# A change to a kernel

A Trainium2 kernel in raw Bass. Each change is traced through the code before it is run; then its result is given, and at the end why.

## The inputs

From the reference program:

~~~python
kernel_name = 'mk_conv_attn_hybrid_d4_conv_nchw128_r4_6cc230'
~~~

The reference program's inputs, by name, type and shape:

~~~text
x: float32 [32, 32, 16, 16]
L0_conv_g: float32 [32]
L0_conv_w_qkv: float32 [384, 32]
L0_conv_mem_kv: float32 [2, 4, 32, 4]
L0_conv_w_out: float32 [32, 128]
L0_conv_b_out: float32 [32]
L1_conv_weight_comp: float32 [32, 169]
L1_conv_kpe: float32 [1, 1, 51, 51]
L2_attn_v_matrix: float32 [4, 8, 1, 32, 32]
L2_attn_q_matrix: float32 [4, 8, 1, 32, 32]
L2_ffn_router_w: float32 [32, 8]
L2_ffn_router_b: float32 [8]
L2_ffn_expert_w: float32 [8, 32, 32]
L2_ffn_expert_b: float32 [8, 32]
L3_attn_Wq: float32 [32, 32]
L3_attn_bq: float32 [32]
L3_attn_Wk: float32 [32, 32]
L3_attn_bk: float32 [32]
L3_attn_Wv: float32 [32, 32]
L3_attn_bv: float32 [32]
L3_attn_Wu: float32 [32, 64]
L3_attn_bu: float32 [64]
L3_attn_pos_w: float32 [1023]
L3_attn_ln_gamma: float32 [64]
L3_attn_ln_beta: float32 [64]
L3_attn_Wf: float32 [64, 32]
L3_attn_bf: float32 [32]
L3_ffn_ffn_w1: float32 [33, 19, 32, 128]
L3_ffn_ffn_b1: float32 [33, 19, 128]
L3_ffn_ffn_w2: float32 [33, 19, 128, 32]
L3_ffn_ffn_b2: float32 [33, 19, 32]
L3_ffn_wq: float32 [33, 19, 32, 32]
L3_ffn_wk: float32 [33, 19, 32, 32]
L3_ffn_wv: float32 [33, 19, 32, 32]
L3_ffn_wo: float32 [33, 19, 32, 32]
L3_ffn_attn_mask: bool [33, 19]
L3_ffn_ffn_mask: bool [33, 19]
~~~

## The kernel

This version passes the check below. Parts that the changes do not touch are left out, as marked.

~~~python
import concourse.bass as bass
import numpy as np
from concourse import mybir
from contextlib import ExitStack
F32 = mybir.dt.float32
BF16 = mybir.dt.bfloat16
I32 = mybir.dt.int32
ALU = mybir.AluOpType
ACT = mybir.ActivationFunctionType
AXX = mybir.AxisListType.X
B, C, H, W = 32, 32, 16, 16
N = H * W
J, G = 4, 8
S = N // 128
COLS = G * N
CH = 512
NCH = COLS // CH
HEADS, DH = 4, 32
MEM = 4
KS, CONV_P = 51, 13
R = H - 1
# ... lines 22 to 25 left out
E = 8
AH, AHD = 4, 8
NB, NOPS, HID = 33, 19, 128
# ... lines 29 to 33 left out
def token_norm(m, sem, name, parts, outs, eps, mean_w, gamma=None, ready=None):
# ... lines 35 to 44 left out
    ps = m.ps
# ... lines 46 to 99 left out
def instance_norm(nc, m, sem, name, src, dst, src_loaded, beside_sp, first_act=None, beside_pool=None, then_act=None):
# ... lines 101 to 103 left out
    inv = sem(name + "_inv")
# ... lines 105 to 123 left out
        def _(act):
            if first_act:
                first_act(act)
            act.wait_ge(moments, G)
            act.activation(m.std8[:, :], m.bag[:, 1:2 * G:2], ACT.Sqrt, bias=m.eps[:, 0:1]).then_inc(std, 1)
            if then_act:
                then_act(act)
        @block.sync
        def _(sp):
            beside_sp(sp)
        if beside_pool:
            @block.gpsimd
            def _(pool):
                beside_pool(pool)
def linear_attention(nc, m, sem):
    ps = m.ps
# ... lines 140 to 196 left out
    with nc.Block() as block:
        @block.tensor
        def _(pe):
# ... lines 200 to 210 left out
            def project(w):
                p, u = order[w]
                j, g = unit(u)
                rows = slice(32 * j, 32 * j + 32)
# ... lines 215 to 287 left out
        def _(dve):
# ... lines 289 to 315 left out
            def normalise(u):
                q = tile(qt, u).rearrange("p j (h d) -> p j h d", h=HEADS)
                st = slice(16 * u, 16 * u + 16)
                dve.wait_ge(qexp_done, u + 1)
                dve.tensor_reduce(by_head(m.qsum[:, st]), q, AXX, ALU.add).then_inc(qsum_ready, 1)
                dve.wait_ge(qsum_ready, u + 1)
                dve.reciprocal(m.qinv[:, st], m.qsum[:, st]).then_inc(qinv_ready, 1)
# ... lines 323 to 359 left out
        def _(act):
# ... lines 361 to 365 left out
            def copy_transposed(p, u):
                j, g = unit(u)
                b = j * G + g
                if p == 0:
                    act.wait_ge(kt_ready, u + 1)
                    act.activation(ekt[:, b:b + 2, :].rearrange("p b n -> p (b n)"), ps[:, 4 + u % 4, :],
                                   ACT.Copy).then_inc(kt_copied, 1)
                else:
                    act.wait_ge(qt_ready, u + 1)
                    act.activation(tile(qf, u), ps[:, 4 + u % 4, :].rearrange("p (j n) -> p j n", j=J),
                                   ACT.Copy).then_inc(qt_copied, 1)
# ... lines 377 to 401 left out
        def _(sp):
            sp.wait_ge(classes, CLASSES)
            sp.dma_start(m.scratch_w, m.wclass[:, :, :]).then_inc(m.classes_stored, 16)
            sp.wait_ge(m.classes_stored, 16)
            sp.wait_ge(qt_copied, UN)
            for half, dst in enumerate((m.bl, m.br)):
                for q in range(8):
                    src = bass.AP(tensor=m.scratch_w.tensor, offset=m.scratch_w.offset + (q + half) * (2 * R + 1),
                                  ap=[[1, W], [CLASSES * (2 * R + 1), C], [1, W]])
                    sp.dma_start(dst[16 * q:16 * q + 16, :, :], src).then_inc(m.loaded_classes, 16)
# ... lines 412 to 431 left out
def peripheral_convolution(nc, m, sem, d):
    ps = m.ps
    zt = m.tmpA
    T = m.big
    yt_ready = sem("cv_zt_ready")
    yt_copied = sem("cv_zt_copied")
    t_ready = sem("cv_t_ready")
    t_copied_a = sem("cv_t_copied_a")
    t_copied_v = sem("cv_t_copied_v")
    turned = sem("cv_turned")
# ... lines 442 to 504 left out
        def _(act):
            for q in range(NCH):
                act.wait_ge(yt_ready, q + 1)
                act.activation(zt[:, :].rearrange("p (s g x) -> p g s x", s=S, g=G)[:, 2 * q:2 * q + 2],
                               ps[:, q, :].rearrange("p (g s x) -> p g s x", g=2, s=S),
                               ACT.Copy).then_inc(yt_copied, 1)
            for w in range(0, NT, 2):
                y, s = divmod(w, S)
                act.wait_ge(t_ready, w + 1)
                act.activation(T[:, s, y, :], ps[:, w % 4, :], ACT.Copy).then_inc(t_copied_a, 1)
            for ci in range(C // 4):
                act.wait_ge(out_ready, ci + 1)
                act.activation(m.co[:, ci, :], ps[:, (4 + ci) % 8, 0:N],
                               ACT.Copy).then_inc(out_copied, 1)
# ... lines 519 to 533 left out
def linear_transformer(nc, m, sem):
    ps = m.ps
# ... lines 536 to 538 left out
    def pair(name):
        return [sem(f"lt_{name}_{hf}") for hf in HALVES]
# ... lines 541 to 546 left out
    m_ready = pair("m_ready")
# ... lines 548 to 559 left out
    def half(t, hf):
# ... lines 561 to 688 left out
def mixture_of_experts(nc, m, sem):
    ps = m.ps
# ... lines 691 to 694 left out
    exp_done = sem("me_exp_done")
# ... lines 696 to 709 left out
    with nc.Block() as block:
# ... lines 711 to 751 left out
        def _(sp):
            sp.wait_ge(norm.done, NCH)
            for j in range(J):
                for e in range(4):
                    sp.dma_start(m.zrep[32 * e:32 * e + 32, j, :], z[32 * j:32 * j + 32, :]).then_inc(repeated, 16)
        def add(dve, k):
# ... lines 758 to 761 left out
        def _(dve):
# ... lines 763 to 769 left out
            l, k, one, sel = (lots(t) for t in (m.lg, m.key, m.one1, m.sel2))
# ... lines 771 to 813 left out
        def _(act):
            norm.act(act)
            act.wait_ge(steps, 3)
            act.activation(m.elg[:, :], m.lg[:, :], ACT.Exp).then_inc(exp_done, 1)
            gt_ps = ps[:, 1:3, :].rearrange("p a n -> p (a n)").bitcast(BF16)
            for h in range(2):
                act.wait_ge(gt_ready, h + 1)
                act.activation(m.gt[:, h * 1024:(h + 1) * 1024], gt_ps[:, h * 1024:(h + 1) * 1024],
                               ACT.Copy).then_inc(gt_copied, 1)
        @block.gpsimd
        def _(pool):
            pool.memset(m.gparts[:, :, 3, :], 0.0).then_inc(parts_made, 1)
def squared_attention(nc, m, sem):
    ps = m.ps
    z = m.z
    vm = m.vm
    vtok = m.tmpA
# ... lines 831 to 834 left out
    split = sem("sa_split")
# ... lines 836 to 851 left out
    pv_ready = sem("sa_pv_ready")
    pv_copied = sem("sa_pv_copied")
    order = [(g, hp, j) for g in range(G) for hp in range(2) for j in range(J)]
    NU = len(order)
# ... lines 856 to 866 left out
    with nc.Block() as block:
        @block.sync
        def _(sp):
            sp.dma_start(m.selqk32[:, :], m.d_selqk).then_inc(sel_loaded, 16)
            for p in range(NPART):
                if p == 0:
                    sp.wait_ge(cast_done, 2 * NCH)
                else:
                    sp.wait_ge(split, NCH * 5 if p == 1 else NCH * 6)
                for j in range(J):
                    sp.dma_start(m.qkstack[32 * p:32 * p + 32, :, j, :],
                                 m.qkparts[32 * j:32 * j + 32, :, p, :]).then_inc(stacked, 16)
        @block.tensor
        def _(pe):
# ... lines 881 to 912 left out
            def scores(u):
# ... lines 914 to 920 left out
                for s in range(S):
                    for k in range(2):
                        rows = slice(64 * k, 64 * k + 64)
# ... lines 924 to 927 left out
            def values(u0):
# ... lines 929 to 932 left out
                for k in range(2):
                    for s in range(S):
                        for u in (u0, u0 + 1):
                            g, hp, j = order[u]
                            h = 2 * hp + k
                            at = 0 if s == 0 else N
# ... lines 939 to 1003 left out
        def _(act):
            norm.act(act)
            for x in range(2):
                for k in range(NCH):
                    c = slice(k * CH, (k + 1) * CH)
                    act.wait_ge(projected, NCH * x + k + 1)
                    act.activation(exact[x][:, c], ps[:, NCH * x + k, :], ACT.Silu,
                                   bias=m.bqk[:, x:x + 1]).then_inc(silu_done, 1)
# ... lines 1012 to 1034 left out
        def _(pool):
            pool.wait_ge(sel_loaded, 16)
            pool.tensor_copy(m.selqk[0:32 * NPART, :, :, :].rearrange("p x a b -> p (x a b)"),
                             m.selqk32[:, :]).then_inc(sel_made, 1)
            pool.wait_ge(v_done, NCH)
            pool.wait_ge(stacked, 16 * NPART * J)
            pool.tensor_tensor(vm[:, :, :, :], vtok[:, :].rearrange("p (t d) -> p t d", d=32).unsqueeze(2)
                               .broadcast_to([128, G * S * J, AH, 32]),
                               m.headmask[:, None, :, :].broadcast_to([128, G * S * J, AH, 32]),
                               ALU.mult).then_inc(v_masked, 1)
            for u in range(1, NU, 2):
                pool.wait_ge(causal_done, u + 1)
                pool.tensor_tensor(diagonal(u), diagonal(u), diagonal(u), ALU.mult).then_inc(diag_squared[1], 1)
    gamma = [(m.gam[:, i:i + 1], m.bet[:, i:i + 1]) for i in range(2)]
    norm = token_norm(m, sem, "sa_norm", [m.sa, m.pa], [m.sa, m.pa], EPS_A, m.blkmean64, gamma)
    u_ready = sem("sa_u_ready")
# ... lines 1051 to 1057 left out
    with nc.Block() as block:
# ... lines 1059 to 1075 left out
        def _(dve):
            norm.dve(dve)
            for w, (i, part) in enumerate(both):
                for k in range(NCH):
# ... lines 1080 to 1082 left out
                    dve.scalar_tensor_tensor(part[:, c], ps[:, 4 * i + k, :], m.bu[:, i:i + 1], part[:, c],
                                             ALU.add, ALU.mult).then_inc(gated, 1)
            for k in range(NCH):
                c = slice(k * CH, (k + 1) * CH)
                dve.tensor_tensor(m.x[:, c], m.x[:, c], z[:, c], ALU.add).then_inc(summed, 1)
            for k in range(NCH):
# ... lines 1089 to 1091 left out
                dve.tensor_tensor(m.x[:, c], m.x[:, c], m.tmpB[:, c], ALU.add).then_inc(summed, 1)
            last_norm.dve(dve)
        @block.scalar
        def _(act):
            norm.act(act)
            for k in range(NCH):
                act.wait_ge(f_ready, k + 1)
                act.activation(m.tmpB[:, k * CH:(k + 1) * CH], ps[:, k, :], ACT.Relu,
                               bias=m.bf[:, 0:1]).then_inc(relu_done, 1)
            last_norm.act(act)
# ... lines 1102 to 1111 stand in the diff
    dve_through = sem("rb_dve_through")
    cleared = sem("rb_cleared")
    probed = sem("rb_probed")
    loaded = sem("rb_loaded")
    NLOAD = 3
    up_loaded = sem("rb_up_loaded")
    mats_ready = sem("rb_mats_ready")
# ... lines 1119 to 1138 stand in the diff
    z2_ready = sem("rb_z2_ready")
# ... lines 1140 to 1148 stand in the diff
        eng.sem_clear(go_sem)
    def registers(eng, name):
        return [eng.alloc_register(f"{name}_{r}") for r in ("step", "op", "code")]
    with nc.Block() as block:
# ... lines 1153 to 1158 stand in the diff
                at = sp.snap(at, min_val=0, max_val=NB * NOPS - 1)
                def row(t):
                    return t[bass.ds(at, 1)]
                sp.dma_start(m.w1[:, :], row(m.d_w1).broadcast_to([J, C, HID])).then_inc(up_loaded, 16)
                sp.dma_start(m.wsm[:, :, :].rearrange("d k (j c) -> d k j c", j=J),
                             row(m.d_small)[0].rearrange("d (k c) -> d k c", k=4)[:, :, None, :]
                             .broadcast_to([C, 4, J, C])).then_inc(matrices, 16)
                sp.dma_start(m.w2f[:, :], row(m.d_w2)[0]).then_inc(loaded, 16)
                sp.dma_start(m.b1[:, :], row(m.d_b1)[0]).then_inc(loaded, 16)
                sp.dma_start(m.b2[:, :], row(m.d_b2).broadcast_to([J, C, 1])).then_inc(loaded, 16)
                state(sp, go["sp"], regs)
        @block.tensor
        def _(pe):
            regs = registers(pe, "pe")
            def probe():
# ... lines 1174 to 1185 stand in the diff
                                   start=True, stop=True)
                mm.then_inc(mats_ready, 1)
                pe.wait_ge(mats_masked, 2)
# ... lines 1189 to 1254 stand in the diff
                    k, j = divmod(w, J)
                    rows = slice(32 * j, 32 * j + 32)
                    if w >= 6:
                        pe.wait_ge(relu_a if w % 2 == 0 else relu_v, (w - 6) // 2 + 1)
                    pe.matmul(ps[:, w % 6, :], m.w1[rows, :], h[rows, k * CH:(k + 1) * CH],
                              start=True, stop=True).then_inc(z1_ready, 1)
                for w in range(J):
                    up(w)
                for k in range(NCH):
                    for w in range(J * (k + 1), min(J * (k + 2), J * NCH)):
                        up(w)
                    if k == 0:
                        pe.wait_ge(loaded, 16 * NLOAD)
                    if k >= 2:
                        pe.wait_ge(z2_copied, k - 1)
                    pe.wait_ge(relu_a, 2 * (k + 1))
                    pe.wait_ge(relu_v, 2 * (k + 1))
# ... lines 1272 to 1290 left out
        def _(act):
            regs = registers(act, "act")
            def clear(loads=False):
                act.sem_inc(settled, 1)
                act.wait_ge(probed, 1)
                act.wait_ge(dve_through, 1)
                if loads:
                    act.wait_ge(matrices, 16)
                    act.wait_ge(up_loaded, 16)
                    act.wait_ge(loaded, 16 * NLOAD)
                for x in per_block:
                    act.sem_clear(x)
                act.sem_inc(cleared, 1)
            def attention():
# ... lines 1305 to 1334 stand in the diff
                               bias=m.b2[:, 0:1]).then_inc(z2_copied, 1)
            def feed_forward():
                act.wait_ge(loaded, 16 * NLOAD)
                for k in range(NCH):
                    for j in (0, 2):
                        w = J * k + j
                        act.wait_ge(z1_ready, w + 1)
                        if w >= 8:
                            act.wait_ge(z2_ready, (w - 8) // J + 1)
                        act.activation(m.z1[:, w % 8, :], ps[:, w % 6, :], ACT.Relu, bias=m.b1[:, 0:1]).then_inc(relu_a, 1)
# ... lines 1345 to 1347 left out
                act.wait_ge(z2_copied, NCH)
            clear()
            state(act, go["act"], regs)
            with act.While(lambda: act.snap(regs[0]) < NB):
                with act.If(act.snap(regs[2]) > 1):
                    attention()
                with act.Else():
                    act.nop()
                with act.If(act.snap(regs[2]) < 3):
                    feed_forward()
                with act.Else():
# ... lines 1359 to 1364 stand in the diff
            def choose():
                n = 0
                def step(ins):
                    nonlocal n
                    ins.then_inc(ctl, 1)
                    n += 1
                    dve.wait_ge(ctl, n)
                r, key, one, sc = ps[0:1, 0, 0:NOPS], m.ckey, m.cone, m.csc
                dve.sem_inc(dve_through, 1)
# ... lines 1374 to 1380 left out
                step(dve.tensor_tensor(m.cprod[:, :, :], m.codes[:, :, :],
                                       one[:, None, :].broadcast_to([1, NB + 1, NOPS]), ALU.mult))
                step(dve.tensor_reduce(m.code[:, :], m.cprod[:, :, :], AXX, ALU.add))
                step(dve.scalar_tensor_tensor(m.cand[:, :], m.code[:, :], 0.5, m.ahead[:, :], ALU.is_gt, ALU.mult))
                step(dve.tensor_reduce(sc[:, 2:3], m.cand[:, :], AXX, ALU.max))
                step(dve.scalar_tensor_tensor(m.cand[:, :], m.revstep[:, :], sc[:, 2:3], m.code[:, :],
                                              ALU.is_equal, ALU.mult))
                dve.tensor_reduce(sc[:, 3:4], m.cand[:, :], AXX, ALU.add).then_inc(ctl, 1)
                dve.tensor_scalar(m.lim[:, :], sc[:, 2:3], -1.0, None, ALU.add).then_inc(ctl, 1)
                dve.tensor_scalar(m.state[:, 0:1], sc[:, 2:3], -1.0, float(TOP), ALU.mult, ALU.add).then_inc(ctl, 1)
                dve.tensor_scalar(m.state[:, 1:2], sc[:, 1:2], -1.0, float(TOP), ALU.mult, ALU.add).then_inc(ctl, 1)
                dve.wait_ge(ctl, n + 1)
                dve.tensor_copy(m.state[:, 2:3], sc[:, 3:4]).then_inc(ctl, 1)
                dve.wait_ge(ctl, n + 5)
                dve.wait_ge(cleared, 1)
                for x in (probed, dve_through, cleared, ctl):
                    dve.sem_clear(x)
# ... lines 1398 to 1435 stand in the diff
                    for j in (1, 3):
                        w = J * k + j
                        dve.wait_ge(z1_ready, w + 1)
                        if w >= 8:
                            dve.wait_ge(z2_ready, (w - 8) // J + 1)
                        dve.tensor_scalar(m.z1[:, w % 8, :], ps[:, w % 6, :], m.b1[:, 0:1], 0.0, ALU.add,
                                          ALU.max).then_inc(relu_v, 1)
                dve.wait_ge(relu_v, 2 * NCH)
            choose()
            state(dve, go_dve, regs)
            with dve.While(lambda: dve.snap(regs[0]) < NB):
                with dve.If(dve.snap(regs[2]) > 1):
                    attention()
                with dve.Else():
                    dve.nop()
                with dve.If(dve.snap(regs[2]) < 3):
                    feed_forward()
                with dve.Else():
                    dve.nop()
                choose()
                state(dve, go_dve, regs)
    with nc.Block() as block:
        @block.vector
        def _(dve):
            for k in range(NCH):
                c = slice(k * CH, (k + 1) * CH)
                dve.tensor_tensor(m.x[:, c], m.x[:, c], h[:, c], ALU.add).then_inc(added, 1)
        @block.sync
        def _(sp):
            stored = sem("rb_stored")
            for k in range(NCH):
                sp.wait_ge(added, k + 1)
                sp.dma_start(m.d_out.rearrange("(g j) c n -> (j c) g n", j=J)[:, 2 * k:2 * k + 2, :],
                             m.x[:, k * CH:(k + 1) * CH].rearrange("p (g n) -> p g n", g=2)).then_inc(stored, 16)
            sp.wait_ge(stored, 16 * NCH)
def place(nc, m, ctx):
    def sb(name, shape, dt=F32):
        return ctx.enter_context(nc.sbuf_tensor(name, shape, dt))
    m.ps = ctx.enter_context(nc.psum_tensor("ps", [128, 8, CH], F32))
    R_ = sb("R", [128, 4 * B * N])
# ... lines 1476 to 1479 left out
    m.tmpA = sb("tmpA", [128, COLS])
    m.tmpB, m.rstd = Q_[:, 0:COLS], Q_[:, COLS:2 * COLS]
    def view(at, names, dims, dt=F32, base=R_):
        size = 1
        for d in dims:
            size *= d
        t = base[:, at:at + (size // 2 if dt == BF16 else size)]
        if dt != F32:
            t = t.bitcast(dt)
        if len(dims) == 1:
            return t
        letters = "abcde"[:len(dims)]
        kw = {letters[i]: dims[i] for i in range(1, len(dims))}
        return t.rearrange(f"p ({' '.join(letters)}) -> p {' '.join(letters)}", **kw)
# ... lines 1494 to 1500 left out
    at = 2 * r
# ... lines 1502 to 1510 left out
    at = 3 * r + COLS + 1024
# ... lines 1512 to 1514 left out
    at = 0
# ... lines 1516 to 1528 left out
    m.qkstack = view(3 * r, "", [2, J, COLS], BF16)
    m.selqk = view(COLS, "", [2, 2, 128], BF16, base=P_)
    m.selqk32 = view(COLS + 256, "", [2 * 2 * 128], base=P_)[0:96]
    m.att = view(3 * r, "", [8, 2, 3 * 128])
# ... lines 1533 to 1540 stand in the diff
        for dims in dims_of:
            out.append(view(at, "", dims, base=t))
            at += int(np.prod(dims))
        assert at == t.shape[1]
        return out
    m.early = sb("early", [128, EARLY])
# ... lines 1547 to 1557 left out
    m.identb = sb("identb", [128, 128], BF16)
# ... lines 1559 to 1561 left out
    m.ones32 = sb("ones32", [128, 32])
# ... lines 1563 to 1587 left out
    m.wsm = view(COLS + 12 * N + 6 * CH + 2 * N + 1280, "", [4, 128])[0:C]
    m.w1 = view(0, "", [HID], base=m.early)
    m.w2f = view(128, "", [C], base=m.early)
    m.b1 = sb("b1", [128, 1])
# ... lines 1592 to 1600 stand in the diff
    m.code = sb("code", [1, NB + 1])
    m.cand = sb("cand", [1, NB + 1])
    m.ahead = sb("ahead", [1, NB + 1])
    m.codes = view(COLS + 1024, "", [NB + 1, NOPS], base=P_)[0:1]
# ... lines 1605 to 1640 left out
def load_second(nc, m, sem, d):
# ... lines 1642 to 1648 left out
    left = sem("l2_left")
# ... lines 1650 to 1695 left out
def conv_attn_hybrid(nc, d):
    m = Mem()
    with ExitStack() as ctx:
        def stages(*runs, last=False):
            sems = []
            with ExitStack() as own:
                def sem(name):
                    sems.append(own.enter_context(nc.semaphore(name)))
                    return sems[-1]
                for run, *args in runs:
                    run(nc, m, sem, *args)
                if not last:
                    with nc.Block() as block:
                        @block.gpsimd
                        def _(pool):
                            for s in sems[0::4]:
                                pool.sem_clear(s)
                        @block.vector
                        def _(dve):
                            for s in sems[1::4]:
                                dve.sem_clear(s)
                        @block.scalar
                        def _(act):
                            for s in sems[2::4]:
                                act.sem_clear(s)
                        @block.tensor
                        def _(pe):
                            for s in sems[3::4]:
                                pe.sem_clear(s)
        place(nc, m, ctx)
# ... lines 1726 to 1732 stand in the diff
        m.classes_stored = ctx.enter_context(nc.semaphore("classes_stored"))
        m.loaded_kpe = ctx.enter_context(nc.semaphore("loaded_kpe"))
        stages((load_first, d), (linear_attention,), (load_second, d), (peripheral_convolution, d),
               (linear_transformer,))
        stages((mixture_of_experts,), (squared_attention,),
               (routed_blocks,), last=True)
def constants():
# ... lines 1740 to 1751 left out
    part, j, e = p // 32, p // E % J, p % E
# ... lines 1753 to 1756 left out
                   & (e[:, None, None] == 4 * (q[None, :, None] % 2) + p // C)).astype(f)
    b = np.arange(B)
    own = (p[:, None] // C == b[None, :] % J)[:, None, :] & (b[None, None, :] // J == np.arange(G)[None, :, None])
    out["gather"] = own.astype(f)
# ... lines 1761 to 1766 stand in the diff
        for h in range(AH):
            for term, part_of in enumerate(terms[x]):
                sel[part_of, h, :, x, h // 2, h % 2, term, :] = np.eye(AHD)
# ... lines 1770 to 1778 left out
def kernel(**inputs):
# ... lines 1780 to 1784 left out
    def tile(t):
        return np.tile(t, (J, 1))
# ... lines 1787 to 1791 left out
    def rows(t, n=128):
# ... lines 1793 to 1798 left out
    early = [c["exchange"], c["ol"], c["orr"], tile(a["L0_conv_w_qkv"].T), a["L0_conv_w_out"].T,
             a["L0_conv_mem_kv"][0].reshape(HEADS * DH, MEM),
             np.tile(a["L0_conv_mem_kv"][1].transpose(2, 0, 1).reshape(MEM, HEADS * DH), (B, 1)), c["memmask"],
             tile(a["L0_conv_g"].reshape(C, 1)), tile(a["L0_conv_b_out"].reshape(C, 1)),
             below(a["L1_conv_weight_comp"])]
    lasting = [c["ident"], c["blkone"], c["causal"], c["headmask"].reshape(128, -1), c["ident32"], c["rank"],
               c["jmask"], rows(a["L2_ffn_router_b"]), np.tile(eb, (128 // E, 1)), rows(a["L3_attn_bv"]),
# ... lines 1806 to 1812 left out
              for n in ("q_matrix", "v_matrix")]
    arrays = {
        "x": a["x"].reshape(B, C, N),
# ... lines 1816 to 1821 stand in the diff
                             + [tile(z_mats[1].transpose(1, 0, 2).reshape(32, -1))], axis=1),
        "ew4": ew.reshape(E // 4, 4 * C, C).transpose(1, 0, 2),
        "masks": np.stack([a[f + "attn_mask"], a[f + "ffn_mask"]]).astype(np.int32).reshape(1, 2, NB * NOPS),
# ... lines 1825 to 1840 left out
~~~

## The check

Each version is built for the chip and then run in the instruction-level simulator with its race detector on. The run must end, and the outputs must be finite and agree with the reference within bounds. A version can fail by a data race, a semaphore race, a deadlock, NaN or inf, wrong values, a read of memory that it has not written, or a refusal by the build. The simulator fills memory that was never written with NaN and refuses most reads of bytes that still belong to an earlier tile.

## Change 1, to the kernel above

~~~diff
--- before.py
+++ after.py
@@ -1102,10 +1102,10 @@
 def routed_blocks(nc, m, sem):
     ps = m.ps
     h = m.h
+    m_ps = ps[:, 7, 0:N // 2].bitcast(BF16)
     TOP = 64
-    ut, htok, y0 = m.tmpA, m.tmpB, m.sa
-    NU = 2 * G
-    go = {e: sem("rb_go_" + e) for e in ("sp", "pe", "act")}
+    ut, vtok = m.tmpA, m.tmpB
+    go = {e: sem("rb_go_" + e) for e in ("sp", "pe", "act", "pool")}
     go_dve = sem("rb_go_dve")
     settled = sem("rb_settled")
     matrices = sem("rb_matrices")
@@ -1119,20 +1119,23 @@
     mats_masked = sem("rb_mats_masked")
     u_ready = sem("rb_u_ready")
     u_copied = sem("rb_u_copied")
-    ht_ready = sem("rb_ht_ready")
-    ht_copied = sem("rb_ht_copied")
+    vt_ready = sem("rb_vt_ready")
+    vt_copied = sem("rb_vt_copied")
     s_ready = sem("rb_s_ready")
     max_done = sem("rb_max_done")
-    negated = sem("rb_negated")
+    parts = sem("rb_parts")
+    m_ready = sem("rb_m_ready")
+    m_copied = sem("rb_m_copied")
+    st_ready = sem("rb_st_ready")
     exp_done = sem("rb_exp_done")
-    t_ready = sem("rb_t_ready")
-    t_copied_a = sem("rb_t_copied_a")
-    t_copied_v = sem("rb_t_copied_v")
     pv_ready = sem("rb_pv_ready")
+    y_kept = sem("rb_y_kept")
+    sum_added = sem("rb_sum_added")
     inv_done = sem("rb_inv_done")
-    y0_done = sem("rb_y0_done")
-    y_ready = sem("rb_y_ready")
-    y_copied = sem("rb_y_copied")
+    bc_ready = sem("rb_bc_ready")
+    y_done = sem("rb_y_done")
+    tables = sem("rb_tables")
+    zeroed = sem("rb_zeroed")
     z1_ready = sem("rb_z1_ready")
     relu_a = sem("rb_relu_a")
     relu_v = sem("rb_relu_v")
@@ -1140,9 +1143,15 @@
     z2_copied = sem("rb_z2_copied")
     ctl = sem("rb_ctl")
     added = sem("rb_added")
-    per_block = [loaded, up_loaded, matrices, mats_ready, mats_masked, u_ready, u_copied, ht_ready, ht_copied, s_ready, max_done, negated,
-                 exp_done, t_ready, t_copied_a, t_copied_v, pv_ready, inv_done, y0_done, y_ready, y_copied,
-                 z1_ready, relu_a, relu_v, z2_ready, z2_copied]
+    per_block = [loaded, up_loaded, matrices, mats_ready, mats_masked, u_ready, u_copied, vt_ready, vt_copied,
+                 s_ready, max_done, parts, m_ready, m_copied, st_ready, exp_done, pv_ready, y_kept, sum_added,
+                 inv_done, bc_ready, y_done, z1_ready, relu_a, relu_v, z2_ready, z2_copied]
+    def rows_of(j):
+        return slice(32 * j, 32 * j + 32)
+    def pair(h):
+        return (2, 3) if h == 0 else (0, 1)
+    def scored(g, h):
+        return 2 * g + h + 1
     def state(eng, go_sem, regs):
         eng.wait_ge(go_sem, 1)
         eng.reg_load(regs, m.state[0:1, 0:3])
@@ -1153,6 +1162,7 @@
         @block.sync
         def _(sp):
             regs = registers(sp, "sp")
+            sp.dma_start(m.atab[:, :], m.d_atab).then_inc(tables, 16)
             state(sp, go["sp"], regs)
             with sp.While(lambda: sp.snap(regs[0]) < NB):
                 at = sp.snap(regs[0], min_val=0, max_val=NB - 1) * NOPS + sp.snap(regs[1], min_val=0, max_val=NOPS - 1)
@@ -1174,12 +1184,66 @@
                 pe.wait_ge(settled, 1)
                 pe.transpose(ps[0:1, 0, 0:C], h[0:C, 0:1], m.ident[0:C, 0:C]).then_inc(probed, 1)
                 pe.sem_clear(settled)
+            def scores(g, j, half):
+                cols = slice(g * N, (g + 1) * N)
+                at = g * N + half * 128
+                return pe.matmul(ps[:, j, half * N:(half + 1) * N], ut[rows_of(j), at:at + 128], h[rows_of(j), cols],
+                                 start=True, stop=True)
+            def shift(g, j):
+                return pe.matmul(ps[:, 4 + j % 2, :].rearrange("p (t n) -> p t n", t=S), m.sel[rows_of(j), g, :],
+                                 m.mrow[rows_of(j), g % 2, None, :].broadcast_to([32, S, N]),
+                                 start=True, stop=False)
+            def turned(g, j, t):
+                at = g * N + t * 128
+                return pe.matmul(ps[:, 4 + j % 2, t * N:(t + 1) * N], h[rows_of(j), at:at + 128],
+                                 ut[rows_of(j), g * N:(g + 1) * N], start=False, stop=(t == S - 1))
+            def pair_scores(g, h_):
+                for half in range(S):
+                    for j in pair(h_):
+                        mm = scores(g, j, half)
+                mm.then_inc(s_ready, 1)
+            def maxima(g):
+                pe.wait_ge(parts, 4 * (g + 1))
+                for s in range(S):
+                    mm = pe.transpose(m_ps[:, s * 128:(s + 1) * 128],
+                                      m.parts[:, g % 2, s, :, :].rearrange("p j r -> p (j r)"), m.identb[:, :])
+                mm.then_inc(m_ready, 1)
+            def pair_turned(g, i):
+                a, b = 2 * i, 2 * i + 1
+                if i == 0:
+                    pe.wait_ge(m_copied, g + 1)
+                if 2 * g + i > 0:
+                    pe.wait_ge(exp_done, 2 * g + i)
+                shift(g, a)
+                shift(g, b)
+                ahead = g + 2 < G
+                if ahead:
+                    pe.wait_ge(max_done, scored(g + 1, i))
+                for t in range(S):
+                    if ahead:
+                        for j in pair(i):
+                            mm = scores(g + 2, j, t)
+                        if t == S - 1:
+                            mm.then_inc(s_ready, 1)
+                    turned(g, a, t)
+                    mm = turned(g, b, t)
+                mm.then_inc(st_ready, 1)
+            def values(g):
+                pe.wait_ge(exp_done, 2 * (g + 1))
+                if g >= 1:
+                    pe.wait_ge(y_kept, g)
+                for t in range(S):
+                    for j in range(J):
+                        at = (2 * g + t) * 128 + 32 * j
+                        pe.matmul(ps[rows_of(j), 6, 0:N], vtok[:, at:at + 32],
+                                  m.et[:, g % 2, j, t * N:(t + 1) * N], start=(t == 0), stop=(t == S - 1))
+            def sums(g):
+                for t in range(S):
+                    for j in range(J):
+                        mm = pe.matmul(ps[rows_of(j), 6, N:2 * N], m.oneg[:, g, :],
+                                       m.et[:, g % 2, j, t * N:(t + 1) * N], start=(t == 0), stop=(t == S - 1))
+                mm.then_inc(pv_ready, 1)
             def attention():
-                for q in range(NCH):
-                    for i in range(4):
-                        t = 4 * q + i
-                        mm = pe.transpose(ps[:, q, i * 128:(i + 1) * 128], h[:, t * 128:(t + 1) * 128], m.ident[:, :])
-                    mm.then_inc(ht_ready, 1)
                 pe.wait_ge(matrices, 16)
                 for i, (a, b) in enumerate(((0, 1), (2, 3))):
                     mm = pe.matmul(ps[:, 6 + i, 0:128], m.wsm[:, a, :], m.wsm[:, b, :],
@@ -1189,66 +1253,40 @@
                 for k in range(NCH):
                     pe.matmul(ps[:, 4 + k, :], m.sabd[:, :], h[:, k * CH:(k + 1) * CH],
                               start=True, stop=True).then_inc(u_ready, 1)
-                def scores(u):
-                    g, jp = divmod(u, 2)
-                    if u == 0:
-                        pe.wait_ge(ht_copied, NCH)
-                    if u % 4 == 0:
-                        pe.wait_ge(u_copied, u // 4 + 1)
-                    if u >= 2:
-                        pe.wait_ge(exp_done, 4 * (u - 1))
-                    for s in range(S):
-                        for i in range(2):
-                            rows = slice(32 * (2 * jp + i), 32 * (2 * jp + i) + 32)
-                            mm = pe.matmul(ps[:, 2 * (u % 2) + i, s * N:(s + 1) * N],
-                                           ut[rows, g * N + s * 128:g * N + (s + 1) * 128],
-                                           h[rows, g * N:(g + 1) * N], start=True, stop=True)
-                    mm.then_inc(s_ready, 1)
-                def transposes(u):
-                    pe.wait_ge(exp_done, 4 * (u + 1))
-                    if u == 0:
-                        pe.wait_ge(u_copied, NCH)
-                    if u >= 1:
-                        pe.wait_ge(t_copied_a, u)
-                        pe.wait_ge(t_copied_v, u)
-                    for i in range(2):
-                        for s in range(S):
-                            for ms in range(S):
-                                at = (2 * i + s) * N + ms * 128
-                                mm = pe.transpose(ps[:, 4 + i, ms * N + s * 128:ms * N + s * 128 + 128],
-                                                  m.ex[:, u % 2, at:at + 128], m.ident[:, :])
-                    mm.then_inc(t_ready, 1)
-                def values(u):
-                    g, jp = divmod(u, 2)
-                    if jp == 0 and g >= 2:
-                        pe.wait_ge(y0_done, g - 1)
-                    pe.wait_ge(t_copied_a, u + 1)
-                    pe.wait_ge(t_copied_v, u + 1)
-                    for part in range(2):
-                        for s in range(S):
-                            t = 2 * g + s
-                            for i in range(2):
-                                j = 2 * jp + i
-                                rows = slice(32 * j, 32 * j + 32)
-                                lhsT = htok[:, t * 128 + 32 * j:t * 128 + 32 * j + 32] if part == 0 else m.ones32[:, :]
-                                mm = pe.matmul(ps[rows, 6 + g % 2, part * N:(part + 1) * N], lhsT,
-                                               m.ext[:, u % 2, (2 * i + s) * N:(2 * i + s + 1) * N],
-                                               start=(s == 0), stop=(s == S - 1))
-                    mm.then_inc(pv_ready, 1)
-                scores(0)
-                scores(1)
-                for u in range(NU):
-                    transposes(u)
-                    if u + 2 < NU:
-                        scores(u + 2)
-                    if u >= 1:
-                        values(u - 1)
-                values(NU - 1)
-                for k in range(NCH):
-                    pe.wait_ge(y0_done, 2 * (k + 1))
-                    pe.matmul(ps[:, k, :], m.vobd[:, :], y0[:, k * CH:(k + 1) * CH],
-                              start=True, stop=True).then_inc(y_ready, 1)
-                pe.wait_ge(y_copied, NCH)
+                pe.wait_ge(u_copied, 1)
+                pair_scores(0, 0)
+                pair_scores(0, 1)
+                for q in range(NCH):
+                    pe.wait_ge(u_copied, q + 1)
+                    for i in range(4):
+                        t = 4 * q + i
+                        mm = pe.matmul(ps[:, 4 + q, i * 128:(i + 1) * 128], h[:, t * 128:(t + 1) * 128], m.vobd[:, :],
+                                       start=True, stop=True)
+                    mm.then_inc(vt_ready, 1)
+                for i in range(2):
+                    pe.wait_ge(max_done, scored(0, i))
+                    pair_scores(1, i)
+                pe.wait_ge(vt_copied, NCH)
+                pe.wait_ge(tables, 16)
+                maxima(0)
+                for g in range(G):
+                    pair_turned(g, 0)
+                    if g >= 1:
+                        values(g - 1)
+                    if g + 1 < G:
+                        maxima(g + 1)
+                    pair_turned(g, 1)
+                    if g >= 1:
+                        sums(g - 1)
+                values(G - 1)
+                sums(G - 1)
+                pe.wait_ge(inv_done, 1)
+                for g in range(G):
+                    mm = pe.matmul(ps[:, g // 2, (g % 2) * N:(g % 2) * N + N], m.bcast[:, g, :], m.inv[:, :],
+                                   start=True, stop=True)
+                    if g % 2:
+                        mm.then_inc(bc_ready, 1)
+                pe.wait_ge(y_done, NCH)
             def feed_forward():
                 pe.wait_ge(up_loaded, 16)
                 def up(w):
@@ -1305,30 +1343,22 @@
                 for k in range(NCH):
                     act.wait_ge(u_ready, k + 1)
                     act.activation(ut[:, k * CH:(k + 1) * CH], ps[:, 4 + k, :], ACT.Copy).then_inc(u_copied, 1)
-                def copy_transposed(u):
-                    act.wait_ge(t_ready, u + 1)
-                    if u >= 2:
-                        act.wait_ge(pv_ready, u - 1)
-                    act.activation(m.ext[:, u % 2, 0:2 * N], ps[:, 4, :], ACT.Copy).then_inc(t_copied_a, 1)
-                    if u % 2:
-                        act.activation(m.ext[:, u % 2, 2 * N:4 * N], ps[:, 5, :], ACT.Copy).then_inc(t_copied_v, 1)
-                for u in range(NU):
-                    act.wait_ge(negated, u + 1)
-                    if u >= 2:
-                        act.wait_ge(t_ready, u - 1)
+                for k in range(NCH):
+                    act.wait_ge(vt_ready, k + 1)
+                    act.activation(vtok[:, k * CH:(k + 1) * CH], ps[:, 4 + k, :], ACT.Copy).then_inc(vt_copied, 1)
+                def keep(g):
+                    act.wait_ge(pv_ready, g + 1)
+                    act.activation(m.yz[:, g, :], ps[:, 6, :], ACT.Copy).then_inc(y_kept, 1)
+                for g in range(G):
                     for i in range(2):
-                        for s in range(S):
-                            q = 2 * i + s
-                            act.activation(m.ex[:, u % 2, q * N:(q + 1) * N],
-                                           ps[:, 2 * (u % 2) + i, s * N:(s + 1) * N], ACT.Exp,
-                                           bias=m.negmx[:, u, q:q + 1]).then_inc(exp_done, 1)
-                    if u >= 1:
-                        copy_transposed(u - 1)
-                copy_transposed(NU - 1)
-                for k in range(NCH):
-                    act.wait_ge(y_ready, k + 1)
-                    act.activation(h[:, k * CH:(k + 1) * CH], ps[:, k, :], ACT.Copy).then_inc(y_copied, 1)
-                act.wait_ge(y_copied, NCH)
+                        act.wait_ge(st_ready, 2 * g + i + 1)
+                        if g >= 2 and i == 0:
+                            act.wait_ge(pv_ready, g - 1)
+                        act.activation(m.et[:, g % 2, 2 * i:2 * i + 2, :], ps[:, 4:6, :], ACT.Exp).then_inc(exp_done, 1)
+                    if g >= 1:
+                        keep(g - 1)
+                keep(G - 1)
+                act.wait_ge(y_done, NCH)
             def down(k):
                 act.wait_ge(z2_ready, k + 1)
                 act.activation(h[:, k * CH:(k + 1) * CH], ps[:, 6 + k % 2, :], ACT.Identity,
@@ -1359,6 +1389,45 @@
                     act.nop()
                 clear(loads=True)
                 state(act, go["act"], regs)
+        @block.gpsimd
+        def _(pool):
+            regs = registers(pool, "pool")
+            pool.memset(m.parts[:, :, :, :, :], 0.0).then_inc(zeroed, 1)
+            pool.wait_ge(zeroed, 1)
+            def split(g):
+                mx = m.mx[:, g, :].rearrange("p (j s) -> p s j", s=S)
+                part = [m.parts[:, g % 2, :, :, 3 * g + i] for i in range(3)]
+                pool.wait_ge(max_done, scored(g, 1))
+                if g >= 2:
+                    pool.wait_ge(m_ready, g - 1)
+                pool.tensor_copy(part[0], mx).then_inc(parts, 1)
+                pool.wait_ge(parts, 4 * g + 1)
+                pool.tensor_tensor(m.left[:, :, :], mx, part[0], ALU.subtract).then_inc(parts, 1)
+                pool.wait_ge(parts, 4 * g + 2)
+                pool.tensor_copy(part[1], m.left[:, :, :]).then_inc(parts, 1)
+                pool.wait_ge(parts, 4 * g + 3)
+                pool.tensor_tensor(part[2], m.left[:, :, :], part[1], ALU.subtract).then_inc(parts, 1)
+            def add_sums(g):
+                pool.wait_ge(y_kept, g + 1)
+                if g == 0:
+                    pool.tensor_copy(m.acc[:, :], m.yz[:, 0, N:2 * N]).then_inc(sum_added, 1)
+                else:
+                    pool.wait_ge(sum_added, g)
+                    pool.tensor_tensor(m.acc[:, :], m.acc[:, :], m.yz[:, g, N:2 * N], ALU.add).then_inc(sum_added, 1)
+            def attention():
+                for g in range(G):
+                    split(g)
+                    if g >= 3:
+                        add_sums(g - 3)
+                for g in range(G - 3, G):
+                    add_sums(g)
+            state(pool, go["pool"], regs)
+            with pool.While(lambda: pool.snap(regs[0]) < NB):
+                with pool.If(pool.snap(regs[2]) > 1):
+                    attention()
+                with pool.Else():
+                    pool.nop()
+                state(pool, go["pool"], regs)
         @block.vector
         def _(dve):
             regs = registers(dve, "dve")
@@ -1398,38 +1467,37 @@
                 for x in list(go.values()) + [go_dve]:
                     dve.sem_inc(x, 1)
             def attention():
-                for q in range(NCH):
-                    dve.wait_ge(ht_ready, q + 1)
-                    dve.tensor_copy(htok[:, q * CH:(q + 1) * CH], ps[:, q, :]).then_inc(ht_copied, 1)
                 dve.wait_ge(mats_ready, 1)
                 dve.scalar_tensor_tensor(m.sabd[:, :], ps[:, 6, 0:128], float(C) ** -0.5, m.blkone[:, :],
                                          ALU.mult, ALU.mult).then_inc(mats_masked, 1)
                 dve.tensor_tensor(m.vobd[:, :], ps[:, 7, 0:128], m.blkone[:, :], ALU.mult).then_inc(mats_masked, 1)
-                def copy_transposed(u):
-                    dve.wait_ge(t_ready, u + 1)
-                    if u >= 2:
-                        dve.wait_ge(pv_ready, u - 1)
-                    dve.tensor_copy(m.ext[:, u % 2, 2 * N:4 * N], ps[:, 5, :]).then_inc(t_copied_v, 1)
-                def normalise(g):
-                    dve.wait_ge(pv_ready, 2 * (g + 1))
-                    dve.reciprocal(m.rd[:, g % 2, :], ps[:, 6 + g % 2, N:2 * N]).then_inc(inv_done, 1)
-                    dve.wait_ge(inv_done, g + 1)
-                    dve.tensor_tensor(y0[:, g * N:(g + 1) * N], ps[:, 6 + g % 2, 0:N], m.rd[:, g % 2, :],
-                                      ALU.mult).then_inc(y0_done, 1)
-                for u in range(NU):
-                    dve.wait_ge(s_ready, u + 1)
-                    b = 2 * (u % 2)
-                    dve.tensor_reduce(m.mx[:, u, :], ps[:, b:b + 2, :].rearrange("p i (s m) -> p (i s) m", s=S),
+                def maximum(g, h_):
+                    a = pair(h_)[0]
+                    dve.wait_ge(s_ready, scored(g, h_))
+                    dve.tensor_reduce(m.mx[:, g, 2 * a:2 * a + 4], ps[:, a:a + 2, :].rearrange("p i (s m) -> p (i s) m", s=S),
                                       AXX, ALU.max).then_inc(max_done, 1)
-                    dve.wait_ge(max_done, u + 1)
-                    dve.tensor_scalar(m.negmx[:, u, :], m.mx[:, u, :], -1.0, None, ALU.mult).then_inc(negated, 1)
-                    if u % 2:
-                        copy_transposed(u - 1)
-                    if u >= 4 and u % 2 == 0:
-                        normalise((u - 4) // 2)
-                normalise(G - 2)
-                normalise(G - 1)
-                dve.wait_ge(y0_done, G)
+                def copy_maxima(g):
+                    dve.wait_ge(m_ready, g + 1)
+                    dve.tensor_copy(m.mrow[:, g % 2, :], m_ps).then_inc(m_copied, 1)
+                for g in range(2):
+                    for i in range(2):
+                        maximum(g, i)
+                copy_maxima(0)
+                for g in range(G):
+                    if g + 2 < G:
+                        maximum(g + 2, 0)
+                    if g + 1 < G:
+                        copy_maxima(g + 1)
+                    if g + 2 < G:
+                        maximum(g + 2, 1)
+                dve.wait_ge(sum_added, G)
+                dve.reciprocal(m.inv[:, :], m.acc[:, :]).then_inc(inv_done, 1)
+                for k in range(NCH):
+                    dve.wait_ge(bc_ready, k + 1)
+                    dve.tensor_tensor(h[:, k * CH:(k + 1) * CH].rearrange("p (g n) -> p g n", g=2),
+                                      m.yz[:, 2 * k:2 * k + 2, 0:N], ps[:, k, :].rearrange("p (g n) -> p g n", g=2),
+                                      ALU.mult).then_inc(y_done, 1)
+                dve.wait_ge(y_done, NCH)
             def feed_forward():
                 dve.wait_ge(loaded, 16 * NLOAD)
                 for k in range(NCH):
@@ -1533,8 +1601,18 @@
     m.sa = view(3 * r + 8 * 768, "", [COLS])
     m.pa = P_[:, 0:COLS]
     m.h = view(0, "", [COLS])
-    m.ex = view(2 * r, "", [2, 4 * N])
-    m.ext = view(2 * r + 8 * N, "", [2, 4 * N])
+    m.et = view(2 * r, "", [2, J, S * N])
+    m.yz = view(2 * r + 4096, "", [G, 2 * N])
+    m.atab = view(3 * r, "", [512 + 256 + 1024])
+    m.sel = view(3 * r, "", [G, 128], BF16)
+    m.oneg = view(3 * r + 512, "", [G, 32])
+    m.bcast = view(3 * r + 768, "", [G, 128])
+    m.parts = view(3 * r + 1792, "", [2, S, J, 32], BF16)
+    m.mrow = view(3 * r + 2048, "", [2, N], BF16)
+    m.mx = view(3 * r + 2304, "", [G, J * S])
+    m.left = view(3 * r + 2368, "", [S, J])
+    m.inv = view(3 * r + 2432, "", [N])
+    m.acc = view(3 * r + 2688, "", [N])
     m.z1 = view(2 * r - 8 * CH, "", [8, CH])
     def packed(t, dims_of):
         out, at = [], 0
@@ -1592,9 +1670,6 @@
     m.b2 = sb("b2", [128, 1])
     m.sabd = view(COLS + 12 * N + 6 * CH + 2 * N + 1024, "", [128])
     m.vobd = view(COLS + 12 * N + 6 * CH + 2 * N + 1152, "", [128])
-    m.mx = view(160, "", [2 * G, 2 * S], base=m.early)
-    m.negmx = view(224, "", [2 * G, 2 * S], base=m.early)
-    m.rd = view(COLS + 12 * N + 6 * CH, "", [2, N])
     m.state = sb("state", [1, 4], I32)
     m.ckey = sb("ckey", [1, NOPS])
     m.cone = sb("cone", [1, NOPS])
@@ -1726,7 +1801,7 @@
         m.scratch_w = nc.dram_tensor("scratch_w", [C, CLASSES, 2 * R + 1], F32, kind="Internal").ap()
         m.scratch_x = nc.dram_tensor("scratch_x", [B, C, N], F32, kind="Internal").ap()
         m.d_out = d.out
-        m.d_selqk = d.selqk
+        m.d_selqk, m.d_atab = d.selqk, d.atab
         m.d_small, m.d_w1, m.d_w2, m.d_b1, m.d_b2 = d.small4, d.w1, d.w2, d.b1, d.b2
         m.loaded = ctx.enter_context(nc.semaphore("loaded"))
         m.loaded_classes = ctx.enter_context(nc.semaphore("loaded_classes"))
@@ -1761,6 +1836,13 @@
     out["scatter"] = own.transpose(2, 1, 0).astype(f)
     out["headmask"] = np.broadcast_to(np.arange(32)[None, :] // AHD == np.arange(AH)[:, None],
                                       (128, AH, 32)).astype(f)
+    r = p % 32
+    sel = (r[:, None] // 3 == np.arange(G))[:, :, None] & np.ones(128, bool)
+    sel = np.where(sel, np.uint16(0xBF80), np.uint16(0)).reshape(128, -1).view(f)
+    oneg = (np.arange(32) % G == np.arange(G)[:, None]).astype(f)
+    bcast = (r[:, None, None] == np.arange(G)[None, :, None]) & (p[:, None, None] // 32 == p[None, None, :] // 32)
+    out["atab"] = np.concatenate([sel, np.broadcast_to(oneg.reshape(1, -1), (128, G * 32)),
+                                  bcast.astype(f).reshape(128, -1)], axis=1)
     terms = ((0, 0, 0, 1, 1, 2), (0, 1, 2, 0, 1, 0))
     sel = np.zeros((3, AH, AHD, 2, 2, 2, 8, AHD), f)
     for x in range(2):
@@ -1816,6 +1898,7 @@
         "early": np.concatenate(early, axis=1),
         "lasting": np.concatenate(lasting, axis=1),
         "gather": c["gather"], "scatter": c["scatter"], "sele": c["sele"], "selqk": c["selqk"],
+        "atab": c["atab"],
         "kpe": a["L1_conv_kpe"].reshape(KS, KS)[::-1, ::-1],
         "pos_w": a["L3_attn_pos_w"][::-1],
         "qv": np.concatenate([diagonal(t) for t in z_mats[0]]
~~~

### Trace

1. Diff, in order.
 - Names: `m_ps` is bank 7 as bf16. `go` gains "pool". New semaphores replace the `ht`, `negated`, `t_`, `y0` and `y_` families, and `per_block` is rewritten.
 - SP: one DMA of `m.atab`, incrementing `tables`.
 - PE attention: scores in banks 0-3, transposed scores in 4 and 5, values and sums in 6, maxima transposes in 7.
 - ACT: copies of `ut` and `vtok`, Exp into `m.et`, `keep` into `m.yz`.
 - Pool: a new stream with `state`, `While`, `split` and `add_sums`.
 - DVE: maxima, `copy_maxima`, one reciprocal, and a final multiply into `h`.
 - `place`: new views at 2r and 3r, while `negmx` and `rd` go. Host: `atab`.

2. Space. `R_` holds 4*B*N = 32768 words, and r is taken as 8192. `et` is 2*4*512 = 4096 words at 2r, and `yz` is 8*512 = 4096 more, ending at 3r. From 3r: sel 0-512, oneg 512-768, bcast 768-1792, which sums to atab's 1792. Then parts 1792-2048, mrow 2048-2304, mx 2304-2368, left to 2376, inv 2432-2688, acc 2688-2944. `sa` begins at 3r+6144. `z1` ends at 2r, `sabd` and `wsm` lie near 9728-10496, and `h` is 0-2048. Nothing overlaps.

3. Who writes first? `atab` comes from the DMA; PE has `pe.wait_ge(tables, 16)` before sel, oneg or bcast. `tables` is not in `per_block`, so later waits pass at 16. `parts` is zeroed and Pool waits `zeroed`; PE learns of it through `parts`. `acc` starts with a copy at g = 0. Covered.

4. Scores banks. `pair(0)` is banks 2,3 and `pair(1)` is 0,1. At g = 0, `pair_turned(0,0)` waits `max_done >= scored(1,0)` = 3, the maximum that read banks 2,3 for g = 1, and then writes g = 2 there. `s_ready` becomes 5, which `maximum(2,0)` awaits. At g = 5 it waits 13 and writes g = 7; at g = 6 and 7 `ahead` is false. No overwrite precedes its read.

5. Banks 4-7 at the start. `sabd` and `vobd` are masked from banks 6,7 before the `u` matmuls. The `vt` matmul of bank 4+q waits `u_copied >= q+1`, and `vt_copied` = 4 precedes the first shift. Later, `pair_turned` waits `exp_done >= 2g+i`, so ACT is out of banks 4,5. Two row tiles into one bank? Bank 4 takes j = 0, then j = 2 only after that wait. Separate.

6. Accumulation. `shift` has start=True over all 512 columns, and `turned` adds with start=False on the same rows. In bank 6, `sums` clears the quadrant bits after `values` has finished its groups; per the Trainium skill's PSUM page only bits are cleared, not data, so the values survive. `values(g)` waits `y_kept >= g`. Sound.

7. Maxima ring, trips 0, 3 and 7. `maxima(g)` waits `parts` 4(g+1): 4, 16, 32. Pool increments four per g. `split(g)` waits `max_done >= 2g+2`, and from g = 2 `m_ready >= g-1`, freeing that buffer. Bank 7 is rewritten by `maxima(g+1)` only after `pair_turned(g,0)` has waited `m_copied >= g+1`. The transpose is bf16 through `identb`, into 128 contiguous columns, the aligned-pair case.

8. Deadlock? At g: PE `pair_turned(g,0)` raises `s_ready`; DVE takes `maximum(g+2,0)`, then `copy_maxima(g+1)`, which needs PE `maxima(g+1)`, which needs Pool and `max_done` 2g+4 from DVE's previous trip. ACT does exp 2g, 2g+1, then `keep(g-1)` on `pv_ready` g, raised by `sums(g-1)` after `pair_turned(g,1)`. `values(g-1)` needs `y_kept` g-1, from ACT's earlier trip. No circle.

9. Tail. `sum_added` reaches 8, DVE inverts, PE broadcasts into banks 0-3, DVE writes `h` after `bc_ready`. PE's earlier reads of `h` precede `inv_done` through `pv_ready`, `y_kept` and `sum_added`. The values are right: `oneg` puts group g in rows with r%8 = g, and `bcast` picks r = g. The bf16 word 0xBF80 is -1, so the shift subtracts the maximum.

10. Operands. Pool touches only SBUF, and no DMA touches PSUM. Legal.

11. Per-block clears. ACT clears after `probed` and `dve_through`. In an attention block DVE has waited `sum_added >= G`, and Pool's last increment is that one, so Pool has finished its waits. Closed for attention.

12. Is the same true of a block without attention? Pool runs `with pool.If(pool.snap(regs[2]) > 1): attention()`, else `pool.nop()`. Code 1 gives feed-forward only: `< 3` and not `> 1`. Pool then does only `state`: `eng.wait_ge(go_sem, 1)`, `eng.reg_load(regs, m.state[0:1, 0:3])`, and the clear `eng.sem_clear(go_sem)`. It signals nobody afterwards.

13. What does DVE do at the end of such a block? `choose()` writes `m.state[:, 0:1]`, `[:, 1:2]` and `[:, 2:3]`, and only afterwards `dve.wait_ge(cleared, 1)`. For the older engines the reads are ordered: SP's `reg_load` precedes the DMAs counted by `loaded`, PE's precedes `z1_ready`, and ACT's precedes `relu_a`, which PE consumes before `z2_ready`. For Pool no semaphore leads from its `reg_load` to DVE: `parts` and `sum_added` rise only in attention, and ACT's `clear` waits on `probed`, `dve_through` and loads alone. The rewrite of `m.state` is therefore unordered with Pool's read. The engines are independent processors that meet only through semaphores, as the Trainium skill's overview page states.

14. A second fault follows in the same place. DVE then runs `for x in list(go.values()) + [go_dve]: dve.sem_inc(x, 1)`, and Pool's `sem_clear(go["pool"])` for the previous block is not ordered before that increment; a late clear would even lose it and hang Pool.

15. Does code 1 occur? The codes come from `attn_mask` and `ffn_mask` in `masks`; the coding lines and the draws are left out. The branches on `> 1` and `< 3`, with `> 0.5` skipping empty blocks, provide for codes 1, 2 and 3, so a feed-forward-only block among 33 is likely but not shown. Lines 1374-1380 of `choose` are left out too; no printed Pool instruction could feed a wait there.

16. Weighing. The attention pipeline closes. The fault is Pool's control handshake in feed-forward-only blocks: the state write comes before the `go` increment, so the data race should be met first, ahead of the semaphore race. A pass remains possible if no such block is chosen.

Verdict before the run: it fails with a data race (chance of passing: 33 in 100).

### Result

The version failed with a data race.

~~~text
RaceCondition: Single-core race (core 0)
WRITE(state) without proper synchronization with prior op READ(state) which is Pool_sequencer instruction #153, but this WRITE is only synchronized with Pool_sequencer instructions through #149.
Prior Instruction I-5508 :  PL TensorLoad wait:S[rb_go_pool]>=1 out=[R[Pool_pool_step], R[Pool_pool_op], R[Pool_pool_code]] in=[dt.int32@state_set:[[4, 1], [1, 3]]] 
Current Instruction I-5790 : DVE TensorScalarPtr out=[dt.int32@state_set:[[4, 1], [1, 1]]] in=[dt.float32@csc_set+2:[[8, 1], [1, 1]], -1, 64] op0=AluOpType.mult reverse0=False op1=AluOpType.add reverse1=False apply_transpose=False is_tensor_scalar_addr=False is_scalar_tensor_tensor=False is_tensor_tensor_scan=False negate_second_output=False  update:S[rb_ctl]++1
~~~

## Trying a fix

Steps 12 and 13 found it: Pool's #153, the `reg_load` of `m.state`, is unordered with DVE's write of `m.state[:, 0:1]`, DVE being synchronized only through #149. Pool must report each round before `choose` writes; this also orders step 14's `sem_clear` before the next `go` increment.

~~~diff
--- before.py
+++ after.py
@@ -1111,4 +1111,5 @@
     matrices = sem("rb_matrices")
     dve_through = sem("rb_dve_through")
+    pool_through = sem("rb_pool_through")
     cleared = sem("rb_cleared")
     probed = sem("rb_probed")
@@ -1422,4 +1423,5 @@
                 for g in range(G - 3, G):
                     add_sums(g)
+            pool.sem_inc(pool_through, 1)
             state(pool, go["pool"], regs)
             with pool.While(lambda: pool.snap(regs[0]) < NB):
@@ -1428,4 +1430,5 @@
                 with pool.Else():
                     pool.nop()
+                pool.sem_inc(pool_through, 1)
                 state(pool, go["pool"], regs)
         @block.vector
@@ -1441,4 +1444,5 @@
                 r, key, one, sc = ps[0:1, 0, 0:NOPS], m.ckey, m.cone, m.csc
                 dve.sem_inc(dve_through, 1)
+                dve.wait_ge(pool_through, 1)
                 step(dve.scalar_tensor_tensor(m.ahead[:, :], m.revstep[:, :], m.lim[:, 0:1], m.revstep[:, :],
                                               ALU.is_le, ALU.mult))
@@ -1463,5 +1467,5 @@
                 dve.wait_ge(ctl, n + 5)
                 dve.wait_ge(cleared, 1)
-                for x in (probed, dve_through, cleared, ctl):
+                for x in (probed, dve_through, pool_through, cleared, ctl):
                     dve.sem_clear(x)
                 for x in list(go.values()) + [go_dve]:
~~~

Each `choose` waits for one Pool increment, issued after the previous `reg_load` and `sem_clear`. The increment before the first `state` serves the first `choose`, so the counts match. DVE clears `pool_through` after its wait and before raising `go`; Pool increments again only after `go`. Pool's attention needs nothing from the next `choose`, so no circle forms. One more semaphore is used, and a later fault in the attention pipeline may have been hidden; neither looks likely. Chance of passing: 85 in 100.

The patched version passed the check.

The run confirms that ordering Pool's `reg_load` and `sem_clear` before the next round removes the race; the patched version was not run on a chip. The patch cures the fault. Its wait at the top of `choose` gives up overlap: the first call now waits for the `m.parts` memset, and in blocks without attention the option scoring follows Pool. By the code, a wait just before the first `m.state` write would do. The added clear was not tested alone.

## Why change 1 failed

The rule is that a shared word may be rewritten only after a semaphore has led from each reader on another engine, directly or through other engines, to the writer, on each branch. Before the change Pool had no stream in `routed_blocks`, and the loads of SP, PE and ACT were followed by signals that DVE awaited. ACT's `cleared` could not stand in for Pool: in a block without attention nothing leads from Pool to ACT, and `cleared` is awaited only after the state writes.

A chip is exposed too: the Trainium skill's overview page says engines run in parallel, meet only through semaphores, and that unsynced access to the same memory is a real hazard. A late Pool could load a mixed state. How often is not run.

The trace in hindsight. The trace's forecast was right. Step 13 decided it: "no semaphore leads from its `reg_load` to DVE", with step 12 giving the branch. Step 2 took r as 8192 because its line is left out. Step 15 guessed that code 1 occurs, since the draws and coding lines are left out; the race makes that likely without printing it. Step 14's second fault is absent from the patched version: Pool's clear precedes its `pool.sem_inc(pool_through, 1)`, which DVE awaits before `dve.sem_inc(x, 1)`. The passing run agrees with the attention steps.

To carry over. When a change adds an engine to a loop that reads a shared control word, check on every branch, including the one where that engine does nothing, that a semaphore leads from its read to the writer before the word is rewritten and, where it clears its own go semaphore, from that clear to the next raise.
